# A change to a kernel

A Trainium2 kernel in raw Bass. Each change is traced through the code before it is run; then its result is given, and at the end why.

## The inputs

The reference program's inputs, by name, type and shape:

~~~text
L0_attn_x: float32 [4, 1024, 256]
L0_attn_wq: float32 [256, 256]
L0_attn_bq: float32 [256]
L0_attn_wk: float32 [256, 256]
L0_attn_bk: float32 [256]
L0_attn_wv: float32 [256, 256]
L0_attn_bv: float32 [256]
L0_attn_wo: float32 [256, 256]
L0_attn_bo: float32 [256]
L0_ffn_wqkv: float32 [2, 256, 1536]
L0_ffn_q_scale: float32 [2, 64]
L0_ffn_k_scale: float32 [2, 64]
L0_ffn_wo: float32 [2, 512, 256]
L0_ffn_ln_g: float32 [2, 256]
L0_ffn_ln_b: float32 [2, 256]
L0_ffn_w1: float32 [2, 256, 1364]
L0_ffn_b1: float32 [2, 1364]
L0_ffn_w2: float32 [2, 682, 256]
L0_ffn_b2: float32 [2, 256]
~~~

## The kernel

This version passes the check below. Parts that the changes do not touch are left out, as marked.

~~~python
import concourse.bass as bass
import itertools
import numpy as np
from concourse import mybir
from contextlib import ExitStack
F32 = mybir.dt.float32
F32R = mybir.dt.float32r
BF16 = mybir.dt.bfloat16
ALU = mybir.AluOpType
ACT = mybir.ActivationFunctionType
AX = mybir.AxisListType
P = 128
# ... lines 13 to 16 left out
NC = T // CH
# ... lines 18 to 30 left out
HT = -(-HID // P)
# ... lines 32 to 43 left out
    def __init__(self, sem, per, credit=0):
        self.sem, self.per, self.credit = sem, per, credit
    def of(self, iteration, item):
        return iteration * self.per + (item + 1 + self.credit)
# ... lines 48 to 64 left out
        sem = lambda name: ctx.enter_context(nc.semaphore(name))
# ... lines 66 to 314 left out
        sem = lambda name: ctx.enter_context(nc.semaphore(name))
# ... lines 316 to 681 left out
        sem = lambda name: ctx.enter_context(nc.semaphore(name))
# ... lines 683 to 891 left out
PAIRS = H2 // 2
PW = 2 * WIN
WPC = CH // WIN
UNITS = NT * PAIRS
GROUPS = UNITS // 2
AHEAD = 3
PARTS = ((0, 0), (0, 1), (1, 0))
GS = 3
# ... lines 900 to 903 left out
OUT_AT, NORM_AT = 5 * PAIRS + 1, 6 * PAIRS
# ... lines 905 to 910 left out
def layers(nc, x_all, out_in, first, ident, neg_half, passed, a):
    with ExitStack() as ctx:
        sb = lambda name, shape, dt=F32: ctx.enter_context(nc.sbuf_tensor(name, shape, dt))
        sem = lambda name: ctx.enter_context(nc.semaphore(name))
# ... lines 915 to 989 left out
        s_ready = count("s_ready2", UNITS, 8)
        s_masked = count("s_masked", 2 * UNITS, 4)
        exp_done = count("exp_done2", 2 * UNITS)
# ... lines 993 to 996 left out
        pt_ready = count("pt_ready", UNITS, 4)
        pt_copied = count("pt_copied", UNITS, 1)
# ... lines 999 to 1012 left out
        gelu_done = count("gelu_done", NC * HT)
        hidden_ready = count("hidden_ready", NC * HT, 2)
        hidden_high = count("hidden_high", NC * HT)
        hidden_split = count("hidden_split", NC * HT, GS)
# ... lines 1017 to 1116 left out
        def _(pe):
# ... lines 1118 to 1120 left out
            def project(it, w, part):
# ... lines 1122 to 1131 left out
                steps = [(k, wp, xp) for k in range(KD) for wp, xp in PARTS]
# ... lines 1133 to 1159 left out
            def scores(it, g):
# ... lines 1161 to 1163 left out
                if g == 0:
                    pe.wait_ge(hidden_ready.sem, hidden_ready.of(it, -2))
# ... lines 1166 to 1179 left out
            def project_out(it, r, m):
# ... lines 1181 to 1184 left out
                if r == 1 and m == 0:
                    pe.wait_ge(s_masked.sem, s_masked.of(it, 2 * UNITS - 1))
                if r == 2 and m == 0:
                    pe.wait_ge(v_copied.sem, v_copied.of(it, NT - 1))
                pe.wait_ge(o_scaled.sem, o_scaled.of(it, t1 // P - 1))
                for k in range(INNER // P):
                    mm = pe.matmul(out_bank(r, m), w_out[:, k, m * P:(m + 1) * P],
                                   o_t[:, k, t0 % CH:t0 % CH + t1 - t0], start=k == 0, stop=k == INNER // P - 1)
                mm.then_inc(wo_ready.sem, 1)
            def tokens_first(it, c):
                pe.wait_ge(mid_ready.sem, mid_ready.of(it, (RUNS if c else 1) * KD - 1))
                if c == 1:
                    pe.wait_ge(hn_t_ready.sem, hn_t_ready.of(it, KD - 1))
                for t in range(TC):
                    for k in range(KD):
                        mm = pe.transpose(ln_ps[t // 2][:, (t % 2) * D + k * P:(t % 2) * D + (k + 1) * P],
                                          x_mid[:, k, c * CH + t * P:c * CH + (t + 1) * P], ident[:, :])
                    if t % 2:
                        mm.then_inc(ln_ready.sem, 1)
            def features_first(it, c):
                pe.wait_ge(hn_ready.sem, hn_ready.of(it, (c + 1) * TC - 1))
                for k in range(KD):
                    for t in range(TC):
                        mm = pe.transpose(ln_ps[k][:, t * P:(t + 1) * P], hn[:, t, k * P:(k + 1) * P],
                                          ident[:, :])
                    mm.then_inc(back_ready.sem, 1)
            def up(it, c, j):
                i = c * HT + j
                pe.wait_ge(hn_t_split.sem, hn_t_split.of(it, (c + 1) * KD - 1))
                if i == 0:
                    pe.wait_ge(pt_copied.sem, pt_copied.of(it, UNITS - 1))
                    pe.wait_ge(o_copied.sem, o_copied.of(it, NT - 1))
                elif i == 1:
                    pe.wait_ge(mid_ready.sem, mid_ready.of(it, RUNS * KD - 1))
                elif i == HT:
                    pe.wait_ge(hidden_ready.sem, hidden_ready.of(it, i - 1))
                elif i == HT + 1:
                    pe.wait_ge(out_ready.sem, out_ready.of(it, KD - 1))
                elif i > 1:
                    pe.wait_ge(hidden_ready.sem, hidden_ready.of(it, i - 2))
                outs = [(0, j, P), (1, HT - 1 + j, P)] if j < HT - 1 else [(0, UT - 1, GL + HL)]
                for bank, tile, rows in outs:
                    steps = [(k, w, h) for k in range(KD) for w, h in PARTS]
                    for n, (k, w, h) in enumerate(steps):
                        mm = pe.matmul(up_pair(c, j)[bank][0:rows, :], w_up(w, k, tile)[:, 0:rows], hn_t[:, h, k, :],
                                       start=n == 0, stop=n == len(steps) - 1)
                mm.then_inc(up_ready.sem, 1)
            def attention(it):
                def turn_probs(u):
                    w = u // PAIRS
                    pe.wait_ge(exp_done.sem, exp_done.of(it, 2 * u + 1))
                    pe.wait_ge(pt_copied.sem, pt_copied.of(it, u - 1))
                    if u == 0:
                        pe.wait_ge(out_ready.sem, out_ready.of(it, -1))
                    for h in range(2):
                        for kt in range(0 if w else 1, 2):
                            mm = pe.transpose(pt_ps[:, (h * 2 + kt) * P:(h * 2 + kt + 1) * P],
                                              p_sb[:, u % 4, h, kt * P:(kt + 1) * P], ident[:, :])
                    mm.then_inc(pt_ready.sem, 1)
                def spread_sums(w):
                    pe.wait_ge(widened.sem, widened.of(it, w))
                    pe.wait_ge(turn_copied.sem, turn_copied.of(it, 2 * min(w + 2, NT - 1) + 1))
                    for p in range(PAIRS):
                        mm = pe.transpose(turn_ps[:, p * P:(p + 1) * P], inv_wide[:, 2 * p:2 * p + 2, :], ident[:, :])
                    mm.then_inc(spread.sem, 1)
                def values(g):
                    w = 2 * g // PAIRS
                    if it > B and g == 0:
                        pe.wait_ge(fin_added.sem, fin_added.of(it - 1 - B, 2))
                    pe.wait_ge(pt_copied.sem, pt_copied.of(it, 2 * g + 1))
                    pe.wait_ge(v_copied.sem, v_copied.of(it, w))
                    if 2 * g % PAIRS == 0:
                        pe.wait_ge(o_copied.sem, o_copied.of(it, w - 1))
                    for h in range(2):
                        for kt in range(0 if w else 1, 2):
                            for u in (2 * g, 2 * g + 1):
                                p, side = place(u, h)
                                head = 2 * p + side
                                mm = pe.matmul(o_ps[side * HD2:(side + 1) * HD2, p * P:(p + 1) * P],
                                               v_sb[:, (w - 1 + kt) % VR, head * HD2:(head + 1) * HD2],
                                               p_t[:, u % 4, h, kt, :], start=kt == (0 if w else 1), stop=kt == 1,
                                               tile_position=(0, side * HD2))
                    mm.then_inc(pv_done.sem, 1)
                for u in range(UNITS + 3):
# ... lines 1269 to 1274 stand in the diff
                        turn(it, w + 1, p)
                    if it > B and u == 1:
                        final_tiles(it - 1, 1, 0, o_ps)
                    if it > B and u == 2:
                        pe.wait_ge(turn_copied.sem, turn_copied.of(it, 3))
                        final_tiles(it - 1, 1, 1, turn_ps)
                    if u >= PAIRS + 2 and (u - 2) % PAIRS == 0:
                        spread_sums((u - 2) // PAIRS - 1)
                    if u == 2:
                        project(it, AHEAD, 2)
                    if p >= 1 and 0 < w < NT - AHEAD:
                        project(it, w + AHEAD, p - 1)
                    if OUT_AT <= u < OUT_AT + KD:
# ... lines 1288 to 1307 stand in the diff
                def project_next(w):
                    if more:
                        for part in range(3):
                            project(it + 1, w, part)
                def turn_next(j):
                    if more:
                        if it >= B and j == 0:
                            pe.wait_ge(fin_added.sem, fin_added.of(it - B, 0))
                        turn(it + 1, 0, j)
                project_out(it, 1, 1)
                project_out(it, 2, 0)
                project_out(it, 2, 1)
                up(it, 0, 0)
                tokens_first(it, 1)
                for j in range(1, HT):
                    up(it, 0, j)
                features_first(it, 1)
                down(0, 0)
                project_next(0)
                down(0, 1)
                up(it, 1, 0)
                up(it, 1, 1)
                if it >= B:
                    pe.wait_ge(turn_copied.sem, turn_copied.of(it, 2 * NT - 1))
                    final_tiles(it, 0, 0, turn_ps)
                project_next(1)
                turn_next(0)
                up(it, 1, 2)
                turn_next(1)
                up(it, 1, 3)
                up(it, 1, 4)
                if it >= B:
                    if more:
                        pe.wait_ge(turn_copied.sem, turn_copied.of(it + 1, 1))
                    else:
                        pe.wait_ge(fin_added.sem, fin_added.of(it - B, 0))
                    final_tiles(it, 0, 1, turn_ps)
                up(it, 1, 5)
                project_next(2)
                if more:
                    scores(it + 1, 0)
                down(1, 0)
                if more:
                    turn(it + 1, 1, 0)
                    scores(it + 1, 1)
                    turn(it + 1, 1, 1)
                down(1, 1)
                if more:
                    for part in range(2):
                        project(it + 1, AHEAD, part)
                if not more:
                    for j in range(2):
                        final_tiles(it, 1, j, ln_ps[j])
            for w in range(AHEAD):
                for part in range(3):
                    project(0, w, part)
                if w == 0:
                    turn(0, 0, 0)
                    turn(0, 0, 1)
            scores(0, 0)
            turn(0, 1, 0)
            scores(0, 1)
            turn(0, 1, 1)
            for part in range(2):
                project(0, AHEAD, part)
            for it in range(LAST):
                attention(it)
                feed_forward(it, True)
            attention(LAST)
            feed_forward(LAST, False)
        @block.scalar
        def _(act):
            for c in (squared, v_copied, turn_copied, pt_copied, o_copied, hn_t_ready):
                act.sem_inc(c.sem, c.credit)
            act.wait_ge(pads, 3)
            def square(it, w):
                act.wait_ge(q_ready.sem, q_ready.of(it, w))
                act.wait_ge(clamped.sem, clamped.of(it, w - 1))
                act.activation(squares[:, :], q_ps, ACT.Square).then_inc(squared.sem, 1)
            def high_weights(l):
# ... lines 1388 to 1431 left out
            def attention(it):
# ... lines 1433 to 1451 left out
                for u in range(UNITS + 3):
                    w, p = u // PAIRS, u % PAIRS
                    if 2 <= u < UNITS + 2:
                        copy_probs(u - 2)
                    if EARLY <= u < UNITS:
# ... lines 1457 to 1470 left out
            def feed_forward(it, more):
                def gelu(c, j):
# ... lines 1473 to 1475 left out
                    act.wait_ge(hidden_split.sem, hidden_split.of(it, i - GS))
# ... lines 1477 to 1479 left out
                def high(c, j):
                    rows = P if j < HT - 1 else HL
                    act.wait_ge(hidden_ready.sem, hidden_ready.of(it, c * HT + j))
# ... lines 1483 to 1610 left out
        def _(dve):
            for c in (qn_ready, sin_ready, s_masked, inv_sum, mid_ready, hn_t_split, hidden_ready, hidden_split, out_ready):
# ... lines 1613 to 1626 left out
            def sums(it, w):
                dve.wait_ge(squared.sem, squared.of(it, w))
                dve.wait_ge(clamped.sem, clamped.of(it, w - 1))
                dve.tensor_reduce(sum_sq[:, 0, :], heads(squares[:, :]), AX.X, ALU.add).then_inc(summed.sem, 1)
# ... lines 1631 to 1694 left out
            def attention(it):
# ... lines 1696 to 1706 left out
                for u in range(UNITS + 4):
                    w, p = u // PAIRS, u % PAIRS
                    if EARLY <= u < UNITS and u % 2 == 0:
                        mask_scores(it, u)
                        mask_scores(it, u + 1)
                    if p == 2 and w + AHEAD + 1 < NT:
                        low_x(it, w + AHEAD + 1)
                    if p == 3 and w + AHEAD < NT:
                        sums(it, w + AHEAD)
                    if u >= PAIRS + 1 and (u - 1) % PAIRS == 0:
                        invert_sums((u - 1) // PAIRS - 1)
                    if u >= PAIRS + 3 and (u - 3) % PAIRS == 0:
                        scale_output((u - 3) // PAIRS - 1)
                    if it > B and u in (1, 3):
                        final_add(it - 1, 1, u // 2, turn_ps if u // 2 else o_ps)
                    if p == 0 and 0 < w < NT - 2:
                        unit_vectors(it, w + 2)
                    if p == 1 and 0 < w < NT - 2:
                        times_sin(it, w + 2)
                    if OUT_AT < u <= OUT_AT + KD:
                        residual(it, 0, u - OUT_AT - 1)
                    if u in (NORM_AT + 1, NORM_AT + 2):
                        statistics(it, 0, u - NORM_AT - 1)
                    if u in (NORM_AT + 3, NORM_AT + 4):
                        normalise(it, 0, u - NORM_AT - 3)
                residual(it, 1, 0)
                split_norm(it, 0)
            def feed_forward(it, more):
                def gated(c, j):
                    rows = P if j < HT - 1 else HL
                    dve.wait_ge(gelu_done.sem, gelu_done.of(it, c * HT + j))
                    slot = gate[0:rows, (c * HT + j) % GS, :]
                    dve.scalar_tensor_tensor(out=slot, in0=up_pair(c, j)[0][0:rows, :], scalar=b_up[0:rows, 0, j:j + 1],
                                             in1=slot, op0=ALU.add, op1=ALU.mult).then_inc(hidden_ready.sem, 1)
                def low(c, j):
                    rows = P if j < HT - 1 else HL
                    dve.wait_ge(hidden_high.sem, hidden_high.of(it, c * HT + j))
                    dve.tensor_tensor(hidden[0:rows, 1, j, :], gate[0:rows, (c * HT + j) % GS, :],
                                      as_float(hidden[0:rows, 0, j, :]), ALU.subtract).then_inc(hidden_split.sem, 1)
                def output(c, m):
                    dve.wait_ge(down_ready.sem, down_ready.of(it, c * KD + m))
                    s = slice(m + c * CH, m + (c + 1) * CH)
                    dve.scalar_tensor_tensor(out=x_mid[:, m, s], in0=down_bank(c, m)[:, :], scalar=b_down[:, m:m + 1],
                                             in1=x_mid[:, m, s], op0=ALU.add, op1=ALU.add).then_inc(out_ready.sem, 1)
                residual(it, 1, 1)
                residual(it, 2, 0)
                residual(it, 2, 1)
                for j in range(HT):
                    if j:
                        low(0, j - 1)
                    gated(0, j)
                    if j == 0:
                        statistics(it, 1, 0)
                        statistics(it, 1, 1)
                    if j == 2:
                        normalise(it, 1, 0)
                        normalise(it, 1, 1)
                    if more and j == 5:
                        if it == B - 1:
                            low_weights(1)
                        for w in range(XR):
                            low_x(it + 1, w)
                low(0, HT - 1)
                split_norm(it, 1)
                output(0, 0)
                if more:
                    sums(it + 1, 0)
                output(0, 1)
                if more:
                    unit_vectors(it + 1, 0)
                for j in range(HT):
                    if j:
                        low(1, j - 1)
                    gated(1, j)
                    if it >= B and j in (1, 4):
                        final_add(it, 0, j // 4, turn_ps)
                    if more and j == 0:
                        times_sin(it + 1, 0)
                    if more and j in (1, 3):
                        low_x(it + 1, XR + j // 2)
                    if more and j == 2:
                        sums(it + 1, 1)
                    if more and j == 3:
                        unit_vectors(it + 1, 1)
                    if more and j == 4:
# ... lines 1792 to 1800 stand in the diff
                    mask_scores(it + 1, 3)
                    unit_vectors(it + 1, 2)
                    times_sin(it + 1, 2)
                output(1, 1)
                if not more:
                    for j in range(2):
                        final_add(it, 1, j, ln_ps[j])
            for w in range(XR):
                low_x(0, w)
            for w in range(AHEAD):
                sums(0, w)
                if w + XR <= AHEAD:
                    low_x(0, w + XR)
                if w < AHEAD - 1:
                    unit_vectors(0, w)
                    times_sin(0, w)
            for u in range(EARLY):
                mask_scores(0, u)
            unit_vectors(0, 2)
            times_sin(0, 2)
            for it in range(LAST):
                attention(it)
                feed_forward(it, True)
            attention(LAST)
            feed_forward(LAST, False)
def build(nc, a):
    with ExitStack() as ctx:
        sb = lambda name, shape, dt=F32: ctx.enter_context(nc.sbuf_tensor(name, shape, dt))
        ident = sb("ident", [P, P])
        ident_b = sb("ident_b", [P, P], BF16)
        causal = sb("causal", [P, CH])
        neg_half = sb("neg_half", [P, 2 * H2])
        passed = ctx.enter_context(nc.semaphore("passed"))
        zeroed = ctx.enter_context(nc.semaphore("zeroed"))
        drawn = ctx.enter_context(nc.semaphore("drawn"))
        with nc.Block() as block:
            @block.gpsimd
            def _(pool):
                pool.memset(ident[:, :], 0.0).then_inc(zeroed, 1)
                pool.memset(ident_b[:, :], 0.0).then_inc(zeroed, 1)
                pool.memset(causal[:, :], 0.0).then_inc(zeroed, 1)
                pool.memset(neg_half[:, :], -0.5).then_inc(zeroed, 1)
                pool.wait_ge(zeroed, 4)
                for m in (ident, ident_b):
                    pool.affine_select(out=m[:, :], in_=m[:, :], compare_op=ALU.not_equal, fill=1.0, base=0,
                                       pattern=[[-1, P]], channel_multiplier=1).then_inc(drawn, 1)
                pool.affine_select(out=causal[:, CH - P:CH], in_=causal[:, CH - P:CH], compare_op=ALU.is_ge, fill=-1e30, base=0,
                                   pattern=[[-1, P]], channel_multiplier=1).then_inc(drawn, 1)
                pool.wait_ge(drawn, 3)
        x_all = sb("x_all", [P, B * NT, D])
        out_in = [ctx.enter_context(nc.sbuf_tensor("att_in", [P, AR, NG, GF], F32)),
                  [ctx.enter_context(nc.semaphore(f"att_in{i}")) for i in range(AR)]]
        with ExitStack() as inner:
            stacks = [inner.enter_context(nc.sbuf_tensor(name, [P, SLOTS, HG, T], BF16))
                      for name in ("q_stack", "k_stack")]
            stacks.append(inner.enter_context(nc.sbuf_tensor("v_all", [P, B * NT * H1 * (HD1 + 1) + VW], F32)))
            stacks.append([inner.enter_context(nc.semaphore(f"stack_in{s}")) for s in range(SLOTS)])
            prepare(nc, x_all, stacks, ident, neg_half, passed, a)
            causal_attention(nc, x_all, stacks, out_in, ident, ident_b, causal, passed, a)
        w_qkv = sb("w_qkv", [P, 2, KD, 3 * INNER], F32R)
        raw_w = sb("v_tok", [P, VR, INNER])[:, :, :].rearrange("p r n -> p (r n)").rearrange("p (k n) -> p k n", k=KD)
        first = (w_qkv, raw_w, sb("head_scale", [P, 4, HD2]), sb("turn_by", [P, NT, 4, HD2]), sb("x_in", [P, KD, T + 1]))
        project_causal(nc, x_all, out_in, first, ident, neg_half, passed, a)
        layers(nc, x_all, out_in, first, ident, neg_half, passed, a)
def rotary_tables():
    f = np.float32
    half = np.arange(0, HD2, 2, dtype=f)
    inv_freq = (f(1.0) / f(10000.0) ** (half / f(HD2))).astype(f)
    t = np.arange(T, dtype=f)
    angle = t[:, None] * inv_freq[None, :]
    base = ((half + f(0.4 * HD2)) / f(1.4 * HD2)).astype(f)
    power = ((t - f(T // 2)) / f(WIN // 2)).astype(f)
    scale = base[None, :] ** power[:, None]
    twice = lambda x: np.concatenate([x, x], axis=-1)
    sign = np.where(np.arange(HD2) < HD2 // 2, f(-1), f(1))
    cos, sin, scale = np.cos(twice(angle)), np.sin(twice(angle)) * sign, twice(scale)
    q = f(-QK_SCALE)
    return np.stack([q * cos * scale, q * sin * scale, cos / scale, sin / scale], axis=1).astype(f)
_NAMES = {"x": "L0_attn_x", "wq": "L0_attn_wq", "bq": "L0_attn_bq", "wk": "L0_attn_wk", "bk": "L0_attn_bk",
          "wv": "L0_attn_wv", "bv": "L0_attn_bv", "wo": "L0_attn_wo", "bo": "L0_attn_bo", "wqkv": "L0_ffn_wqkv",
# ... lines 1881 to 1900 left out
~~~

## The check

Each version is built for the chip and then run in the instruction-level simulator with its race detector on. The run must end, and the outputs must be finite and agree with the reference within bounds. A version can fail by a data race, a semaphore race, a deadlock, NaN or inf, wrong values, a read of memory that it has not written, or a refusal by the build. The simulator fills memory that was never written with NaN and refuses most reads of bytes that still belong to an earlier tile.

## Change 1, to the kernel above

~~~diff
--- before.py
+++ after.py
@@ -1269,6 +1269,8 @@
                     w, p = u // PAIRS, u % PAIRS
                     if EARLY <= u < UNITS and u % 2 == 0:
                         scores(it, u // 2)
+                    if u == UNITS + 1:
+                        features_first(it, 0)
                     if 2 <= u < UNITS + 2:
                         turn_probs(u - 2)
                     if p < 2 and 0 < w < NT - 1:
@@ -1288,20 +1290,19 @@
                         project_out(it, 0, u - OUT_AT)
                     if u == NORM_AT:
                         tokens_first(it, 0)
-                    if u == NORM_AT + 5:
-                        features_first(it, 0)
                     if u == UNITS + 1:
                         project_out(it, 1, 0)
                     if u >= 4 and u % 2 == 0:
                         values((u - 4) // 2)
             def feed_forward(it, more):
                 def down(c, m):
-                    pe.wait_ge(hidden_split.sem, hidden_split.of(it, (c + 1) * HT - 2))
+                    pe.wait_ge(hidden_ready.sem, hidden_ready.of(it, c * HT + HT - 2 - c))
+                    pe.wait_ge(hidden_split.sem, hidden_split.of(it, (c + 1) * HT - 3))
                     steps = [(j, w, h) for j in range(HT) for w, h in PARTS]
                     for n, (j, w, h) in enumerate(steps):
                         rows = P if j < HT - 1 else HL
-                        if n == (HT - 1) * len(PARTS):
-                            pe.wait_ge(hidden_split.sem, hidden_split.of(it, (c + 1) * HT - 1))
+                        if j >= HT - 2 and n == j * len(PARTS):
+                            pe.wait_ge(hidden_split.sem, hidden_split.of(it, c * HT + j))
                         mm = pe.matmul(down_bank(c, m)[:, :], w_down(w, j, m)[0:rows], hidden[0:rows, h, j, :],
                                        start=n == 0, stop=n == len(steps) - 1)
                     mm.then_inc(down_ready.sem, 1)
@@ -1792,9 +1793,9 @@
                         times_sin(it + 1, 1)
                 low(1, HT - 1)
                 if more:
+                    sums(it + 1, 2)
                     mask_scores(it + 1, 0)
                     mask_scores(it + 1, 1)
-                    sums(it + 1, 2)
                 output(1, 0)
                 if more:
                     mask_scores(it + 1, 2)
~~~

### Trace

1. Diff, in order.
 - PE `attention`: `features_first(it, 0)` moves from u = NORM_AT+5 to u = UNITS+1, ahead of `turn_probs(UNITS-1)`. It touches `ln_ps`, `hn_ready` and `back_ready`.
 - PE `down`: the opening wait becomes `hidden_ready` item c*HT+HT-2-c plus `hidden_split` item (c+1)*HT-3. Separate split waits stand at j = HT-2 and j = HT-1. It touches `hidden` and `down_bank`.
 - DVE `feed_forward`: `sums(it + 1, 2)` moves above `mask_scores` 0 and 1. It touches `sum_sq`, `squares`, `squared` and `clamped`.

2. Constants. The PE calls `up(it, 1, 5)` last, so HT = 6; `PARTS` has 3 entries. PAIRS appears to be 4, because `p == 3` is used. OUT_AT is then 21 and NORM_AT 24. If NT = 8, UNITS = 32 and the move is from u = 29 to u = 33. The loop runs to u = 34, so the call still occurs once per iteration.

3. Operands of `down(0, m)`. Before j = 0 the PE waits for split item 3; `low(0, 3)` follows `high` of item 3 through `hidden_high`, so both halves of tiles 0..3 are written. At n = 12, j = 4 waits for item 4. At n = 15, j = 5 waits for item 5. For c = 1 the items are 9, 10 and 11. Each tile read has a wait on its own item.

4. Does the weaker opening wait free the destination bank too early? For c = 0, old split item 4 implied `gated(0, 4)`. New split item 3 does not, since DVE runs `low(0, 3)` before `gated(0, 4)`. The added wait is `hidden_ready` item 0+6-2-0 = 4, which restores that guard. `gated` itself waits on `gelu_done`, so ACT's read of that pair is also covered.

5. For c = 1 the item is 6+4-1 = 9, while items 10 and 11 may still be pending. Which banks remain busy? `up` at i = 6 waits for item 5, and i = 7 waits for the output of `down(0, ·)`; items 7, 9, 11 therefore share one pair and 6, 8, 10 the other. `scores(it+1, 0)` waits on `hidden_ready.of(it+1, -2)` = 12(it+1)+1 = item 10 of `it`, so scores occupy the even pair. `turn_probs(0)` waits for the last `out_ready`, which points `down_bank(1, ·)` at the odd pair.

6. Item 11 also uses that odd pair. However `outs = ... else [(0, UT - 1, GL + HL)]` makes j = 5 write bank 0 alone. Bank 1 of the odd pair was last read for item 9, exactly the item waited on. The old wait, item 10, did not cover item 11 either, so `down_bank(1, 0)` could not have been bank 0. `down(1, 1)` follows `down(1, 0)`, whose j = 5 step waits for split item 11, after `gated(1, 5)`. The definition of `down_bank` is left out, but the printed waits agree.

7. Can `down` wait on something behind itself? DVE's `low` and `gated` for items up to 11 precede `output(c, 0)`, and the needed `up` calls precede `down` on PE. No printed cycle arises.

8. Moved `features_first`. DVE normalises chunk 0 at u = 27 and 28, so `hn_ready` comes earlier. Does the delay block PE? At u = 32 PE runs `turn_probs(30)`, needing `pt_copied` item 29, and `values(14)`, needing item 29 as well. If ACT waited on `back_ready` before copying unit 29, PE and ACT would lock. ACT's place for the `hn_t` copy is left out; any place after `copy_probs(29)` serves. The call stands before `turn_probs(31)`, so an ACT copy placed before `copy_probs(31)` is served.

9. `ln_ps` reuse after the move: `tokens_first(it, 1)` waits for `hn_t_ready` of KD-1. `project_out(it, 1, 0)` at u = 33 still follows and waits for the last masked score. DVE's `split_norm(it, 0)` comes after its loop. ACT's own order is untouched.

10. Moved `sums`. It waits for `squared` item 2, which needs `q_ready` from `project_next(2)`, issued on PE before `scores(it+1, 0)`, and `clamped` item 1. Could ACT place exps of units 0 and 1 before square 2? Those would need masks now behind `sums`. That ACT order is left out; the DVE prologue has `sums(0, 2)` before every mask and forms no cycle. `sum_sq` keeps its `clamped` wait, and no masked buffer overlaps it in the printed lines.

11. Forecast. The riskiest new access is `down(1, 0)` starting after item 9, closed by j = 5 writing bank 0 only. The residual risk is a deadlock against ACT's unprinted order in steps 8 and 10. No printed line yields a fault, so a pass is expected.

Verdict before the run: it passes the check (chance of passing: 75 in 100).

### Result

The version passed the check. It also gave the right result on a Trainium2 chip.

## Why change 1 passed

A near version failed with a data race:

~~~text
PsumBankConflict: PSUM bank conflict (core 0): PE WRITE(pt_ps2) and the earlier DVE READ(pt_ps2) both use PSUM bank 6, partitions 0-31, and nothing orders them: the earlier instruction is DVE instruction #2051 and engine PE is only synchronized with DVE instructions through #2050.
[cut]
~~~

From that version to this one:

~~~diff
--- before.py
+++ after.py
@@ -1297,4 +1297,5 @@
             def feed_forward(it, more):
                 def down(c, m):
+                    pe.wait_ge(hidden_ready.sem, hidden_ready.of(it, c * HT + HT - 2 - c))
                     pe.wait_ge(hidden_split.sem, hidden_split.of(it, (c + 1) * HT - 3))
                     steps = [(j, w, h) for j in range(HT) for w, h in PARTS]
~~~

The easiest place to break is the opening of `down(0, m)`. The passing kernel opened with `hidden_split.of(it, (c + 1) * HT - 2)`, item 4 for c = 0 and HT = 6. DVE runs `gated(0, 4)` before `low(0, 4)`, so that wait also implied that `gated` had finished reading `up_pair(0, 4)` in PSUM.

The change waits for split item 3 instead. At j = 4 DVE issues `low(0, 3)` and then `gated(0, 4)`, so item 3 says nothing about that read. The near version lacked only the `hidden_ready` line. Its message fits: PE is synchronized through DVE #2050, `low(0, 3)`, while #2051, `gated(0, 4)`, may still read `pt_ps2` in bank 6 as PE writes it. The added line orders no other DVE read, so the passing run identifies this one.

The added `hidden_ready.of(it, c * HT + HT - 2 - c)` is item 4 for c = 0 and restores the order. For c = 1 it is item 9, already implied by split item 9, since `gated(1, 3)` precedes `low(1, 3)`.

The deciding rule comes from the message and the Trainium skill's PSUM page: a TensorE write and a VectorE read of one bank and quadrant must be ordered. The near version on a chip: not run. For c = 0 the data in `hidden` is covered by the opening wait on split item 3 and the waits on split items 4 and 5 at j = 4 and j = 5.

The trace in hindsight. The forecast was right. Step 4 decided it: split item 3 no longer covers `gated(0, 4)`, and `hidden_ready` item 4 does. That is the near version's fault, named before its message was available. One sentence of step 7 is too wide: items up to 11 precede `output(1, 0)`, but only items 0 to 5 precede `output(0, 0)`. Those are the items that `down(0, m)` needs, so the step's conclusion stands. Step 2 guessed PAIRS = 4 and NT = 8. Steps 5 and 6 inferred the banks of `up_pair` and `down_bank` from waits, since their definitions are left out. Steps 8 and 10 rested on ACT's left-out order. The pass settles the deadlock doubts of those two steps for this build.

To carry over. When a matmul's opening wait on a later product is moved to an earlier item, check which PSUM reads the old wait implied through the other engine's order, and whether a new wait covers the bank's last reader as well as the operands.
